# A change to a kernel

A Trainium2 kernel in raw Bass. Each change is traced through the code before it is run; then its result is given, and at the end why.

## The reference

~~~python
import numpy as np
import jax
import jax.numpy as jnp
def _softmax(x, axis=-1):
    return jax.nn.softmax(x, axis=axis)
def _gelu(x):
    return jax.nn.gelu(x, approximate=True)
def _silu(x):
    return jax.nn.silu(x)
def _sigmoid(x):
    return jax.nn.sigmoid(x)
def _layernorm(x, axis=-1, eps=1e-05):
    m = jnp.mean(x, axis=axis, keepdims=True)
    v = jnp.var(x, axis=axis, keepdims=True)
    return (x - m) / jnp.sqrt(v + eps)
def _scatter_add(tgt, idx, src, axis=0):
    return tgt.at[idx].add(src)
def _segment_sum(src, seg, n):
    return jax.ops.segment_sum(src, seg, n)
kernel_name = 'mk_adaln_d1_jaxref_r8_2d99ca'
def setup_inputs(seed: int=0):
    np.random.seed(seed)
    _w = jnp.asarray
    def _L0_attn_setup():
        import jax, jax.numpy as jnp
        import numpy as np
        B, S, D = (2, 256, 128)
        H = 16
        DK = 128
        DV = 128
        EPS = 1e-05
        key = jax.random.key(seed)
        k1, k2, k3, k4 = jax.random.split(key, 4)
        x = jax.random.normal(k1, (B, S, D), dtype=jnp.float32)
        Wq = jax.random.normal(k2, (DK, D), dtype=jnp.float32) * 0.02
        Wk = jax.random.normal(k3, (DK, D), dtype=jnp.float32) * 0.02
        Wv = jax.random.normal(k4, (DV, D), dtype=jnp.float32) * 0.02
        return {'x': x, 'Wq': Wq, 'Wk': Wk, 'Wv': Wv}
    _L0_attn_in = _L0_attn_setup()
    def _L0_ffn_setup():
        import jax, jax.numpy as jnp
        import numpy as np
        B, S, D, H, E, K = (2, 256, 128, 256, 8, 2)
        key = jax.random.key(seed)
        ks = jax.random.split(key, 8)
        s_in = 1.0 / np.sqrt(D)
        s_hid = 1.0 / np.sqrt(H)
        return {'x': jax.random.normal(ks[0], (B, S, D), dtype=jnp.float32), 'w1': jax.random.normal(ks[1], (E, D, H), dtype=jnp.float32) * s_in, 'b1': jax.random.normal(ks[2], (E, H), dtype=jnp.float32) * 0.01, 'w2': jax.random.normal(ks[3], (E, D, H), dtype=jnp.float32) * s_in, 'b2': jax.random.normal(ks[4], (E, H), dtype=jnp.float32) * 0.01, 'w3': jax.random.normal(ks[5], (E, H, D), dtype=jnp.float32) * s_hid, 'b3': jax.random.normal(ks[6], (E, D), dtype=jnp.float32) * 0.01, 'gate_w': jax.random.normal(ks[7], (D, E), dtype=jnp.float32) * s_in}
    _L0_ffn_in = _L0_ffn_setup()
    _L0_c = _w((lambda *s: np.random.randn(*s).astype(np.float32) * 0.05)(16, 128))
    _L0_wmod = _w((lambda *s: np.random.randn(*s).astype(np.float32) * 0.05)(128, 6 * 128) * 128 ** (-0.5))
    _d = {'L0_attn_x': _L0_attn_in['x'], 'L0_attn_Wq': _L0_attn_in['Wq'], 'L0_attn_Wk': _L0_attn_in['Wk'], 'L0_attn_Wv': _L0_attn_in['Wv'], 'L0_ffn_w1': _L0_ffn_in['w1'], 'L0_ffn_b1': _L0_ffn_in['b1'], 'L0_ffn_w2': _L0_ffn_in['w2'], 'L0_ffn_b2': _L0_ffn_in['b2'], 'L0_ffn_w3': _L0_ffn_in['w3'], 'L0_ffn_b3': _L0_ffn_in['b3'], 'L0_ffn_gate_w': _L0_ffn_in['gate_w'], 'L0_c': _L0_c, 'L0_wmod': _L0_wmod}
    _x0 = _d['L0_attn_x']
    _d['L0_attn_x'] = jax.random.normal(jax.random.fold_in(jax.random.key(seed), 1), (16, 512, 128), dtype=_x0.dtype)
    del _x0
    return _d
def reference(L0_attn_x, L0_attn_Wq, L0_attn_Wk, L0_attn_Wv, L0_ffn_w1, L0_ffn_b1, L0_ffn_w2, L0_ffn_b2, L0_ffn_w3, L0_ffn_b3, L0_ffn_gate_w, L0_c, L0_wmod):
    def _L0_attn_ref(x, Wq, Wk, Wv):
        import jax, jax.numpy as jnp
        import numpy as np
        B, S, D = (2, 256, 128)
        H = 16
        DK = 128
        DV = 128
        EPS = 1e-05
        b, s, d = x.shape
        dkh = DK // H
        dvh = DV // H
        Q = (x @ Wq.T).reshape(H, b, s, dkh)
        K = (x @ Wk.T).reshape(H, b, s, dkh)
        V = (x @ Wv.T).reshape(H, b, s, dvh)
        scores = jnp.einsum('hbqd,hbkd->hbqk', Q, K)
        atten = jax.nn.softmax(scores, axis=-1)
        out = jnp.einsum('hbqk,hbkd->hbqd', atten, V).reshape(b, s, -1)
        y = out + x
        mu = jnp.mean(y, axis=(1, 2), keepdims=True)
        var = jnp.var(y, axis=(1, 2), keepdims=True)
        return (y - mu) / jnp.sqrt(var + EPS)
    def _L0_ffn_ref(x, w1, b1, w2, b2, w3, b3, gate_w):
        import jax, jax.numpy as jnp
        import numpy as np
        B, S, D, H, E, K = (2, 256, 128, 256, 8, 2)
        logits = jnp.einsum('bsd,de->bse', x, gate_w)
        top_vals, top_idx = jax.lax.top_k(logits, K)
        gate_scores = jax.nn.softmax(top_vals, axis=-1)
        onehot = jax.nn.one_hot(top_idx, E, dtype=x.dtype)
        w_dense = jnp.einsum('bsk,bske->bse', gate_scores, onehot)
        h = jax.nn.silu(jnp.einsum('bsd,edh->ebsh', x, w1) + b1[:, None, None, :]) * (jnp.einsum('bsd,edh->ebsh', x, w2) + b2[:, None, None, :])
        expert_out = jnp.einsum('ebsh,ehd->ebsd', h, w3) + b3[:, None, None, :]
        return jnp.einsum('ebsd,bse->bsd', expert_out, w_dense)
    x = L0_attn_x
    mod = (_silu(L0_c) @ L0_wmod).reshape(L0_c.shape[0], 6, 1, -1)
    sa, ca, ga, sb, cb, gb = (mod[:, 0], mod[:, 1], mod[:, 2], mod[:, 3], mod[:, 4], mod[:, 5])
    ga = (2 * (ga >= 0) - 1) * jnp.maximum(jnp.abs(ga), 0.25)
    gb = (2 * (gb >= 0) - 1) * jnp.maximum(jnp.abs(gb), 0.25)
    h = _layernorm(x, axis=-1) * (1 + ca) + sa
    x = x + ga * _L0_attn_ref(h, L0_attn_Wq, L0_attn_Wk, L0_attn_Wv)
    h = _layernorm(x, axis=-1) * (1 + cb) + sb
    x = x + gb * _L0_ffn_ref(h, L0_ffn_w1, L0_ffn_b1, L0_ffn_w2, L0_ffn_b2, L0_ffn_w3, L0_ffn_b3, L0_ffn_gate_w)
    return x
_drawn_inputs = setup_inputs
def setup_inputs(seed=0):
    import zlib
    import numpy as np
    out = dict(_drawn_inputs(seed))
    spreads = {}
    factors = {'L0_attn_Wq': 8.0,
     'L0_attn_Wk': 8.0,
     'L0_attn_Wv': 8.0,
     'L0_ffn_b1': 50.381,
     'L0_ffn_b2': 53.035,
     'L0_ffn_b3': 30.673}
    for name, (base, spread) in spreads.items():
        noise = np.random.default_rng([zlib.crc32(name.encode()), seed]).standard_normal(out[name].shape)
        drawn = base * np.exp(spread * noise) if base else spread * noise
        out[name] = jnp.asarray(drawn.astype(out[name].dtype))
    for name, factor in factors.items():
        out[name] = (out[name] * factor).astype(out[name].dtype)
    return out
~~~

## The kernel

This version passes the check below. Parts that the changes do not touch are left out, as marked.

~~~python
from contextlib import ExitStack
import numpy as np
import concourse.bass as bass
from concourse import mybir
F32 = mybir.dt.float32
BF16 = mybir.dt.bfloat16
F32R = mybir.dt.float32r
U32 = mybir.dt.uint32
I32 = mybir.dt.int32
ALU = mybir.AluOpType
ACT = mybir.ActivationFunctionType
AX_X = mybir.AxisListType.X
P = 128
NB, S, D = 16, 512, 128
HEADS, DK = 16, 8
G = D // DK
TOK = S // HEADS
PARTS = 3
ROWS = PARTS * PARTS * DK
MROW = 96
QUADS = 16
STEPS = 4 * QUADS
LAG = 9
RELAYS_AHEAD = [(r, half) for r in range(10, QUADS) for half in range(1 + r % 2)]
RELAYS_LATE = [(r, half) for r in range(5) for half in range(1 + r % 2)]
TT = S // P
E, HID = 8, 256
HC = HID // P
EPS = 1e-5
DMA = 16
def misc_uses(b):
    uses = [
        (1, "max_rows", b - 1, 3), (2, "x_turn", b + 1, 0), (3, "q", b + 1, 0), (4, "mean", b - 2, 0),
        (5, "max_rows", b, 0), (6, "k", b + 1, 0), (7, "v", b + 1, 0), (8, "var", b - 2, 0),
        (9, "max_rows", b, 1), (11, "z_turn", b - 2, 0), (13, "max_rows", b, 2),
    ]
    return [u for u in uses if 0 <= u[2] < NB]
# ... lines 38 to 42 left out
MISC = misc_table()
MISC_PER_STAGE = len(misc_uses(5))
def misc_index(what, b, g=0):
    if isinstance(b, int):
        return MISC[(what, b, g)]
    return (b - 5) * MISC_PER_STAGE + MISC[(what, 5, g)]
def build(nc, x, wqT, wkT, wvT, w1, b1T, w2, b2T, w3, b3, gate_w, cT, wmod, out):
    ctx = ExitStack()
    with ctx:
        def sb(name, shape, dt=F32):
            return ctx.enter_context(nc.sbuf_tensor(name, shape, dt))
        def sem(name):
            return ctx.enter_context(nc.semaphore(name))
        def dram(name, shape, dt=F32):
            return nc.dram_tensor(name, shape, dt, kind="Internal").ap()
        q_dram = dram("q_dram", [PARTS, DK, G, S], BF16)
        k_dram = dram("k_dram", [PARTS, DK, G, S], BF16)
        v_dram = dram("v_dram", [S, D])
        h_dram = dram("h_dram", [NB, D, S])
        o_dram = dram("o_dram", [2, DK + 1, G, S])
# ... lines 63 to 73 left out
        w1_sb = sb("w1_sb", [P, E, HID])
        w2_sb = sb("w2_sb", [P, E, HID])
# ... lines 76 to 84 left out
        mod_abs = sb("mod_abs", [P, 2, NB])
        mod_sign = sb("mod_sign", [P, 2, NB])
        gb_rows = sb("gb_rows", [NB, D])
        k_land = sb("k_land", [P, G, S], BF16)
        v_land = sb("v_land", [P, HEADS * 4, DK])
        Vt = sb("Vt", [P, 2, HEADS * 4, 2 * DK])
        probs = sb("probs", [P, 8, S])
# ... lines 92 to 104 left out
        q_parts = sb("q_parts", [P, PARTS, S], BF16)
        k_parts = sb("k_parts", [P, PARTS, S], BF16)
# ... lines 107 to 144 left out
        pick = sb("pick", [P, 2, TT, E])
        w_dense = [sb(f"w_dense{i}", [P, TT, 32]) for i in range(2)]
        w_rows = [sb(f"w_rows{i}", [P, P]) for i in range(2)]
        with ExitStack() as attention:
            def sb_attention(name, shape):
                return attention.enter_context(nc.sbuf_tensor(name, shape, BF16))
            Qt0 = sb_attention("Qt0", [P, HEADS, S])
            Kt0 = sb_attention("Kt0", [P, HEADS, S])
            q_land = sb_attention("q_land", [P, G, S])
            Qt = [Qt0, sb_attention("Qt1", [P, HEADS, S])]
            Kt = [Kt0, sb_attention("Kt1", [P, HEADS, S])]
        hidden = [sb(f"hidden{i}", [P, S])[:] for i in range(4)]
        gate_act = sb("gate_act", [P, HC, S])
        acc = sb("acc", [P, 2, TT, D])
        x2 = sb("x2", [P, 2, TT, D])
        y_out = sb("y_out", [P, 2, TT, D])
        h2T = [sb(f"h2T{i}", [P, S])[:] for i in range(2)]
        f_norm = sb("f_norm", [P, TT, D])
        h_parts = [[sb(f"h_part{i}{j}", [P, S], F32R)[:] for j in range(2)] for i in range(2)]
        w1_parts = sb("w1_parts", [P, 2, E, HID], F32R)
        w2_parts = sb("w2_parts", [P, 2, E, HID], F32R)
        bank = [ctx.enter_context(nc.psum_tensor(f"bank{i}", [P, S], F32)) for i in range(8)]
        score_a = bank[0:3]
        score_b = bank[3:6]
        pv_bank = bank[6]
# ... lines 170 to 173 left out
        def front_bank(b):
            return score_a[0] if isinstance(b, int) and b == 0 else misc
# ... lines 176 to 178 left out
        s_expert_w = sem("s_expert_w")
        s_const = sem("s_const")
        s_clear = sem("s_clear")
        s_c_silu = sem("s_c_silu")
        s_mod_mm = sem("s_mod_mm")
        s_mod_chain = sem("s_mod_chain")
        s_mod = sem("s_mod")
# ... lines 186 to 194 left out
        s_x_rstd = sem("s_x_rstd")
# ... lines 196 to 199 left out
        s_split_k = [sem(f"s_split_k{i}") for i in range(4)]
        s_q_stored = sem("s_q_stored")
        s_k_stored = sem("s_k_stored")
        s_v_stored = sem("s_v_stored")
        s_q_landed = sem("s_q_landed")
        s_k_landed = sem("s_k_landed")
        s_q_relaid = sem("s_q_relaid")
        s_k_relaid = sem("s_k_relaid")
        s_v_relaid = sem("s_v_relaid")
        s_v_loaded = sem("s_v_loaded")
        s_a = sem("s_a")
# ... lines 211 to 213 left out
        s_b = sem("s_b")
# ... lines 215 to 230 left out
        s_y_rstd = sem("s_y_rstd")
# ... lines 232 to 235 left out
        s_w_first = sem("s_w_first")
        s_w_rest = sem("s_w_rest")
# ... lines 238 to 263 left out
        def over_stages(eng, stage):
            stage(0, 0)
            stage(1, 1)
            with eng.Fori(1, NB // 2 - 1, 1) as i:
                stage(2 * i, 0)
                stage(2 * i + 1, 1)
            for b in range(NB - 2, NB + 1):
                stage(b, b % 2)
        def b_is(b, n):
            return isinstance(b, int) and b == n
        def has(b, first, last):
            return not isinstance(b, int) or first <= b <= last
        def later(b, n=1):
            return not isinstance(b, int) or b >= n
        N_CONST = 11
        def wait_apart(eng, semaphore, value):
            if isinstance(value, bass.RuntimeValue):
                value = eng.to_reg(value)
            eng.wait_ge(s_const, N_CONST)
            eng.wait_ge(semaphore, value)
        def split(eng, src, rest, parts, done, k):
            eng.tensor_copy(parts[:, 0], src).then_inc(done[0], 1)
            eng.wait_ge(done[0], k + 1)
            eng.tensor_tensor(rest, src, parts[:, 0], ALU.subtract).then_inc(done[1], 1)
            wait_apart(eng, done[1], k + 1)
            eng.tensor_copy(parts[:, 1], rest).then_inc(done[2], 1)
            eng.wait_ge(done[2], k + 1)
            eng.tensor_tensor(parts[:, 2], rest, parts[:, 1], ALU.subtract).then_inc(done[3], 1)
        def relay_k(eng, par, g):
            eng.tensor_copy(
                Kt[par][:].rearrange("p n q -> p (n q)").bitcast(I32)
                .rearrange("p (n g s) -> p n g s", n=HEADS, g=G)[:, 4 * g:4 * g + 4],
                k_land[:].rearrange("p g s -> p (g s)").bitcast(I32)
                .rearrange("p (g n s) -> p n g s", n=HEADS, g=G)[:, 4 * g:4 * g + 4]).then_inc(s_k_relaid, 1)
        @block.sync
        def _(sp):
            for dst, src in (
# ... lines 301 to 304 left out
            def x_load(b):
                if later(b):
                    wait_apart(sp, s_x_norm, TT * b)
                sp.dma_start(x_in[:], x[b].rearrange("(t p) c -> p t c", p=P)).then_inc(s_x_in, DMA)
            def front_store(b, what):
                if what == "x_turn":
                    wait_apart(sp, s_misc_read, misc_index("x_turn", b) + 1)
                    sp.dma_start(h_dram[b], hT[:]).then_inc(s_h_stored, DMA)
                if what == "q":
                    sp.wait_ge(s_split_q[3], b + 1)
                    for i in range(PARTS):
                        sp.dma_start(q_dram[i].rearrange("d g s -> g d s"), q_parts[:, i]).then_inc(s_q_stored, DMA)
                if what == "k":
                    sp.wait_ge(s_split_k[3], b + 1)
                    for i in range(PARTS):
                        sp.dma_start(k_dram[i].rearrange("d g s -> g d s"), k_parts[:, i]).then_inc(s_k_stored, DMA)
                if what == "v":
                    sp.wait_ge(s_misc_read, misc_index("v", b) + 1)
                    sp.dma_start(v_dram.rearrange("(t p) c -> p t c", p=P), v_f[:]).then_inc(s_v_stored, DMA)
            def q_load(b):
                if later(b):
                    wait_apart(sp, s_q_relaid, HEADS * b)
                sp.wait_ge(s_q_stored, (b + 1) * PARTS * DMA)
                for i in range(PARTS):
                    row = i * PARTS * DK
                    sp.dma_start(q_land[row:row + PARTS * DK],
                                 q_dram[i:i + 1].rearrange("i d g s -> i d (g s)").broadcast_to([PARTS, DK, G * S]))\
                        .then_inc(s_q_landed, DMA)
            def k_load(b):
                if later(b):
                    wait_apart(sp, s_k_relaid, 4 * b)
                sp.wait_ge(s_k_stored, (b + 1) * PARTS * DMA)
                for i in range(PARTS):
                    row = i * PARTS * DK
                    sp.dma_start(k_land[row:row + PARTS * DK], k_dram.rearrange("j d g s -> (j d) g s"))\
                        .then_inc(s_k_landed, DMA)
            def v_load(b):
                if later(b):
                    wait_apart(sp, s_v_relaid, b)
                sp.wait_ge(s_v_stored, (b + 1) * DMA)
                for g in range(4):
                    sp.dma_start(
                        v_land[32 * g:32 * g + TOK].rearrange("p (n i) d -> p n (i d)", n=HEADS),
                        v_dram.rearrange("(n p) (g w) -> g p n w", p=TOK, g=4)[g]).then_inc(s_v_loaded, DMA)
            def max_move(b, par, g):
                sp.wait_ge(s_misc_read, misc_index("max_rows", b, g) + 1)
                for i in range(PARTS):
                    sp.dma_start(Qt[par][MROW + i:MROW + i + 1, 4 * g:4 * g + 4]
                                 .rearrange("o h (c p) -> o (h c) p", p=P), max_rows[16 * i:16 * i + 16])\
                        .then_inc(s_max_moved, DMA)
            def o_store(b, par, g):
                sp.wait_ge(s_o, 4 * b + g + 1)
                for h in range(4):
                    sp.dma_start(
                        o_dram[par, :, :, P * g + TOK * h:P * g + TOK * h + TOK],
                        o_sb[32 * h:32 * h + DK + 1, g % 2, :].rearrange("d (g s) -> d g s", s=TOK))\
                        .then_inc(s_o_stored[g % 2], DMA)
# ... lines 362 to 391 left out
            def stage(b, par):
# ... lines 393 to 409 left out
                    o_store(b - 1, 1 - par, 2)
                if has(b, 0, NB - 2):
                    front_store(b + 1, "q")
                    q_load(b + 1)
                    front_store(b + 1, "v")
                if has(b, 0, NB - 1):
                    max_move(b, par, 1)
                if has(b, 0, NB - 2):
                    front_store(b + 1, "k")
                    k_load(b + 1)
                if has(b, 1, NB):
                    o_store(b - 1, 1 - par, 3)
                if has(b, 0, NB - 2):
# ... lines 423 to 448 left out
            front_store(0, "x_turn")
            x_load(1)
            sp.wait_ge(s_clear, 4)
            front_store(0, "q")
            front_store(0, "k")
            q_load(0)
            k_load(0)
            front_store(0, "v")
            v_load(0)
            over_stages(sp, stage)
# ... lines 459 to 473 left out
        def _(pool):
# ... lines 475 to 488 left out
            def split_q(b):
                wait_apart(pool, s_misc_read, misc_index("q", b) + 1)
                if later(b):
                    wait_apart(pool, s_q_stored, b * PARTS * DMA)
                split(pool, q_f[:], q_rest[:], q_parts, s_split_q, b)
# ... lines 494 to 498 left out
            def split_max(b, g):
                gg = 4 * b + g
                pool.wait_ge(s_max, (gg + 1) * 16)
                if g or later(b):
                    pb, pg = (b, g - 1) if g else (b - 1, 3)
                    wait_apart(pool, s_misc_full, misc_index("max_rows", pb, pg) + 1)
                split(pool, neg_max[:, g % 2], max_rest[:], max_parts, s_split_max, gg)
            def keys(b, par, g):
                wait_apart(pool, s_k_landed, (b + 1) * PARTS * DMA)
                if g == 0 and later(b, 2):
                    wait_apart(pool, s_b, (b - 1) * STEPS)
                relay_k(pool, par, g)
            def relay_v(b, par):
                wait_apart(pool, s_v_loaded, (b + 1) * 4 * DMA)
                if later(b, 2):
                    wait_apart(pool, s_pv, (b - 1) * QUADS)
                pool.tensor_copy(Vt[:, par, :, 0:DK], v_land[:]).then_inc(s_v_relaid, 1)
            def x_power(b):
                pool.wait_ge(s_x_ve, b + 1)
                pool.tensor_tensor(x_rstd[:], x_ve[:], neg_half[:], ALU.pow).then_inc(s_x_rstd, 1)
            def y_power(b):
                pool.wait_ge(s_misc_read, misc_index("var", b) + 1)
                pool.tensor_tensor(y_rstd[:], y_ve[:], neg_half[:, 0:1], ALU.pow).then_inc(s_y_rstd, 1)
            def add_h(b):
                pool.wait_ge(s_back, (b + 1) * 3 * DMA)
                pool.tensor_tensor(attn[:], num[:], den_inv[:], ALU.mult).then_inc(s_attn, 1)
                pool.wait_ge(s_attn, b + 1)
                if later(b):
                    pool.wait_ge(s_z, b)
                pool.tensor_tensor(y[:], attn[:], h_back[:], ALU.add).then_inc(s_y, 1)
            def f_power(b):
                pool.wait_ge(s_f_ve, b + 1)
                pool.tensor_tensor(f_rstd[:], f_ve[:], neg_half[:], ALU.pow).then_inc(s_f_rstd, 1)
            def stage(b, par):
# ... lines 533 to 538 left out
                if has(b, 2, NB + 1):
                    add_h(b - 2)
                if has(b, 0, NB - 1):
                    keys(b, par, 2)
                    keys(b, par, 3)
                    split_max(b, 0)
                if has(b, 0, NB - 2):
                    split_q(b + 1)
# ... lines 547 to 550 left out
                    split_k(b + 1)
                if has(b, 2, NB + 1):
                    y_power(b - 2)
                if has(b, 0, NB - 1):
                    split_max(b, 2)
                if has(b, 0, NB - 2):
                    keys(b + 1, 1 - par, 0)
                    keys(b + 1, 1 - par, 1)
            x_power(0)
            pool.wait_ge(s_split_k[3], 1)
            pool.wait_ge(s_split_q[3], 1)
            pool.wait_ge(s_k_relaid, 2)
            over_stages(pool, stage)
            add_h(NB - 1)
            f_power(1)
            y_power(NB - 1)
            with pool.Fori(2, NB, 1) as b:
                f_power(b)
        @block.vector
        def _(dve):
            def clear(t):
                dve.memset(t[:].rearrange("p g s -> p (g s)").bitcast(I32), 0).then_inc(s_clear, 1)
            clear(q_land)
            link_count = [0]
            def link(ins):
                link_count[0] += 1
                ins.then_inc(s_mod_chain, 1)
                dve.wait_ge(s_mod_chain, link_count[0])
# ... lines 579 to 590 left out
            def aggregate(st, mv, ve, k, s_st, s_mv, s_ve):
                wait_apart(dve, s_st, TT * (k + 1))
                for t in range(TT):
                    dve.bn_aggr(mv[:, t], st[:, t]).then_inc(s_mv, 1)
                dve.wait_ge(s_mv, TT * (k + 1))
                dve.tensor_scalar(ve[:], mv[:, :, 1], EPS, None, ALU.add).then_inc(s_ve, 1)
# ... lines 597 to 604 left out
            def front_stats(b, tiles):
                if tiles[0] == 0:
                    dve.wait_ge(s_x_in, (b + 1) * DMA)
                for t in tiles:
                    dve.bn_stats(x_stats[:, t], x_in[:, t]).then_inc(s_x_stats, 1)
            def front_norm(b, tiles):
                if tiles[0] == 0:
                    dve.wait_ge(s_x_rstd, b + 1)
                    shift_of(x_mv, x_rstd, x_shift, b, s_x_shift)
                    if later(b):
                        dve.wait_ge(s_misc_full, misc_index("x_turn", b - 1) + 1)
                normalise(x_in, x_norm, x_rstd, x_shift, tiles, s_x_norm)
# ... lines 617 to 735 left out
            front_stats(0, range(TT))
            aggregate(x_stats, x_mv, x_ve, 0, s_x_stats, s_x_mv, s_x_ve)
            front_norm(0, range(TT))
            clear(k_land)
            dve.memset(pv_bank[:], 0.0).then_inc(s_clear, 1)
            dve.wait_ge(s_clear, 2)
            dve.memset(k_land[MROW:MROW + PARTS], 1.0).then_inc(s_clear, 1)
            dve.wait_ge(s_misc_read, misc_index("q", 0) + 1)
            split(dve, q_f[:], q_rest[:], q_parts, s_split_q, 0)
            dve.wait_ge(s_misc_read, misc_index("k", 0) + 1)
            split(dve, k_f[:], k_rest[:], k_parts, s_split_k, 0)
            front_stats(1, range(TT))
            dve.wait_ge(s_k_landed, PARTS * DMA)
            relay_k(dve, 0, 0)
            relay_k(dve, 0, 1)
            over_stages(dve, stage)
            for e in range(0, E, 2):
                for k, (w, parts) in enumerate(((w1_sb, w1_parts), (w2_sb, w2_parts))):
                    dve.wait_ge(s_w_first, e + k + 1)
                    dve.tensor_tensor(parts[:, 1, e:e + 2], w[:, e:e + 2], parts[:, 0, e:e + 2].bitcast(F32),
                                      ALU.subtract).then_inc(s_w_rest, 1)
            def expert(b, par, e):
                for c in range(HC):
                    u = (b * E + e) * HC + c
                    slot = HC * (e % 2) + c
                    dve.wait_ge(s_act, u + 1)
                    if e >= 2 or later(b):
                        dve.wait_ge(s_down, b * E + e - 1)
                    dve.scalar_tensor_tensor(hidden[slot], up_bank[2 * c + 1][:], b2_sb[:, c, e:e + 1],
                                             gate_act[:, c], ALU.add, ALU.mult).then_inc(s_hid, 1)
# ... lines 766 to 786 left out
            def end_piece(e):
                steps = {0: end_inv, 2: end_stats, 4: end_dev, 6: end_var, 7: end_z, E: end_x2}
                if e in steps:
                    steps[e](NB - 1)
            def f_batch(b, par, ahead):
                for e in range(E):
                    expert(b, par, e)
                    if e:
                        add_expert(b, par, e - 1)
                    if b_is(b, 0):
                        end_piece(e)
                    if ahead:
                        f_piece(b + 1, 1 - par, e)
                add_expert(b, par, E - 1)
                finish(b, par)
                if b_is(b, 0):
                    end_piece(E)
# ... lines 804 to 811 left out
        def _(act):
# ... lines 813 to 815 left out
            def evacuate(what, b, g=0):
                act.wait_ge(s_misc_full, misc_index(what, b, g) + 1)
                if what == "x_turn":
                    if later(b):
                        act.wait_ge(s_h_stored, b * DMA)
                    ins = act.activation(hT[:], misc[:], ACT.Identity, bias=mod[:, 0, bass.ds(b, 1)],
                                         scale=mod[:, 1, bass.ds(b, 1)])
                if what == "q":
                    if later(b):
                        act.wait_ge(s_split_q[1], b)
                    ins = act.activation(q_f[:], misc[:], ACT.Copy)
                if what == "k":
                    if later(b):
                        act.wait_ge(s_split_k[1], b)
                    ins = act.activation(k_f[:], misc[:], ACT.Copy)
                if what == "v":
                    if later(b):
                        act.wait_ge(s_v_stored, b * DMA)
                    ins = act.activation(v_f[:].rearrange("p t c -> p (t c)"), misc[:], ACT.Copy)
                if what == "max_rows":
                    if g or later(b):
                        act.wait_ge(s_max_moved, (4 * b + g) * PARTS * DMA)
                    ins = act.activation(max_rows[:], misc_bf[0:PARTS * 16, 0:P], ACT.Copy)
                ins.then_inc(s_misc_read, 1)
            def exps(b, j, middle):
                if j >= 2 or later(b):
                    act.wait_ge(s_pv, b * QUADS + j - 1)
                for h in range(4):
                    n = b * STEPS + 4 * j + h
                    act.wait_ge(s_b, n + 1)
                    act.activation(probs[:, 4 * (j % 2) + h], score_b[(4 * j + h) % 3][:], ACT.Exp).then_inc(s_exp, 1)
                    if h == 1:
                        middle()
            def relay_q(b, par, n):
                act.wait_ge(s_q_landed, (b + 1) * PARTS * DMA)
                if n == 0 and later(b, 2):
                    act.wait_ge(s_b, (b - 1) * STEPS)
                act.activation(Qt[par][:, n].rearrange("p (g s) -> p g s", g=G),
                               q_land[:, :, TOK * n:TOK * n + TOK], ACT.Copy).then_inc(s_q_relaid, 1)
            def copy_o(b, g):
                act.wait_ge(s_pv, b * QUADS + 4 * g + 4)
                if g >= 2 or later(b):
                    act.wait_ge(s_o_stored[g % 2], (2 * b + g // 2) * 4 * DMA)
                act.activation(o_sb[:, g % 2], pv_bank[:], ACT.Copy).then_inc(s_o, 1)
            def f_piece(b, par, e):
                if e == 2:
                    act.wait_ge(s_f_full, 4 * b + 1)
                    act.activation(h2T[par], front_bank(b)[:], ACT.Identity, bias=mod[:, 3, bass.ds(b, 1)],
                                   scale=mod[:, 4, bass.ds(b, 1)])
                    act.activation(h_parts[par][0], front_bank(b)[:], ACT.Identity, bias=mod[:, 3, bass.ds(b, 1)],
                                   scale=mod[:, 4, bass.ds(b, 1)]).then_inc(s_f_read, 1)
                if e == 4:
                    act.wait_ge(s_gap, b + 1)
                    if later(b):
                        act.wait_ge(s_score, 2 * b)
                    act.activation(top_tanh[:], top_gap[:], ACT.Tanh, scale=0.5).then_inc(s_tanh, 1)
                if e == 5:
                    act.wait_ge(s_f_full, 4 * b + 3)
                    act.activation(w_rows[par][:], front_bank(b)[:, 0:P], ACT.Copy).then_inc(s_f_read, 1)
            def stage(b, par):
                def relay(r, half):
                    if (r, half) in RELAYS_LATE and has(b, 0, NB - 1):
                        relay_q(b, par, len(RELAYS_AHEAD) + RELAYS_LATE.index((r, half)))
                    if (r, half) in RELAYS_AHEAD and has(b, 0, NB - 2):
                        relay_q(b + 1, 1 - par, RELAYS_AHEAD.index((r, half)))
                for r in range(QUADS):
                    middle = lambda: relay(r, 0)
                    if r < LAG and has(b, 1, NB):
                        exps(b - 1, r + QUADS - LAG, middle)
                    elif r >= LAG and has(b, 0, NB - 1):
                        exps(b, r - LAG, middle)
                    else:
                        middle()
                    if r <= LAG and (r + QUADS - LAG) % 4 == 0 and has(b, 1, NB):
                        copy_o(b - 1, (r + QUADS - LAG) // 4 - 1)
                    if r == LAG + 4 and has(b, 0, NB - 1):
                        copy_o(b, 0)
                    for q, what, db, g in misc_uses(5):
                        if q == r and what in ("x_turn", "q", "k", "v", "max_rows"):
                            if has(b, max(0, 5 - db), NB - 1 + 5 - db):
                                evacuate(what, b + (db - 5), g)
                    relay(r, 1)
                    if b_is(b, NB) and 1 <= r <= E:
                        f_piece(0, 0, r - 1)
            for what in ("x_turn", "q", "k", "v"):
                evacuate(what, 0)
            for k in range(len(RELAYS_AHEAD)):
                relay_q(0, 0, k)
            over_stages(act, stage)
            act.wait_ge(s_expert_w, (4 + HC + TT) * DMA)
            act.wait_ge(s_b, NB * STEPS)
            for e in range(0, E, 2):
                for w, parts in ((w1_sb, w1_parts), (w2_sb, w2_parts)):
                    act.activation(parts[:, 0, e:e + 2], w[:, e:e + 2], ACT.Copy).then_inc(s_w_first, 1)
            def expert(b, par, e):
                for c in range(HC):
                    u = (b * E + e) * HC + c
                    act.wait_ge(s_up, u + 1)
                    if e or later(b):
                        act.wait_ge(s_hid, u - 1)
                    act.activation(gate_act[:, c], up_bank[2 * c][:], ACT.Silu, bias=b1_sb[:, c, e:e + 1])\
                        .then_inc(s_act, 1)
            def f_batch(b, par, ahead):
                for e in range(E):
                    expert(b, par, e)
                    if ahead:
                        f_piece(b + 1, 1 - par, e)
# ... lines 923 to 930 left out
        def _(pe):
# ... lines 932 to 974 left out
            def pass_a(b, par, r, h):
                n, c = 4 * (r // 4) + h, r % 4
                m = b * STEPS + 4 * r + h
                if r % 4 == 0 and h == 0:
                    pe.wait_ge(s_q_relaid, HEADS * b + r + 4)
                    pe.wait_ge(s_k_relaid, 4 * b + r // 4 + 1)
                s = 4 * r + h
                if s >= 3:
                    pe.wait_ge(s_max, m - 2)
                elif s == 0 and later(b):
                    pe.wait_ge(s_max, m)
                pe.matmul(score_a[s % 3][:], Qt[par][:, n, P * c:P * c + P], Kt[par][:, n],
                          start=True, stop=True).then_inc(s_a, 1)
# ... lines 988 to 1060 left out
            def expert(b, par, e):
                if e == 0:
                    pe.wait_ge(s_h_rest, b + 1)
                for c in range(HC):
                    u = (b * E + e) * HC + c
                    if e or later(b):
                        pe.wait_ge(s_hid, u - 1)
                    for k, w in enumerate((w1_parts, w2_parts)):
                        for i, j in ((0, 0), (0, 1), (1, 0)):
                            ins = pe.matmul(up_bank[2 * c + k][:], w[:, i, e, P * c:P * c + P], h_parts[par][j],
                                            start=(i + j == 0), stop=(i == 1))
                    ins.then_inc(s_up, 1)
            def down(b, par, e):
                w = b * E + e
                pe.wait_ge(s_hid, HC * (w + 1))
                if e >= 2 or later(b):
                    pe.wait_ge(s_acc, w - 1)
                for t in range(TT):
                    for c in range(HC):
                        ins = pe.matmul(down_bank[e % 2][:, P * t:P * t + P],
                                        hidden[HC * (e % 2) + c][:, P * t:P * t + P], w3_sb[:, e, c],
                                        start=(c == 0), stop=(c == HC - 1))
                ins.then_inc(s_down, 1)
            def end_piece(e):
                if e == 3:
                    pe.wait_ge(s_o, 4 * NB)
                    fill("mean", NB - 1)
                if e == 5:
                    fill("var", NB - 1)
                if e == E:
                    fill("z_turn", NB - 1)
            def f_batch(b, par, ahead):
                for e in range(E):
                    if b_is(b, 0) and e % 2 == 0:
                        pe.wait_ge(s_w_rest, e + 2)
                    expert(b, par, e)
                    if e:
                        down(b, par, e - 1)
                    if b_is(b, 0):
                        end_piece(e)
                    if ahead:
                        f_piece(b + 1, 1 - par, e)
                down(b, par, E - 1)
                if b_is(b, 0):
                    end_piece(E)
            pe.wait_ge(s_expert_w, (4 + HC + TT) * DMA)
            pe.wait_ge(s_exp, NB * STEPS)
            pe.wait_ge(s_f_read, 4)
            f_batch(0, 0, True)
            f_batch(1, 1, True)
# ... lines 1111 to 1115 left out
def kernel(**inputs):
# ... lines 1117 to 1128 left out
    args = {n[3:]: nc.dram_tensor(n, v.shape, F32, kind="ExternalInput").ap() for n, v in laid.items()}
    args["out"] = nc.dram_tensor("out", (NB, S, D), F32, kind="ExternalOutput").ap()
# ... lines 1131 to 1133 left out
~~~

## The check

Each version is built for the chip and then run in the instruction-level simulator with its race detector on. The run must end, and the outputs must be finite and agree with the reference within bounds. A version can fail by a data race, a semaphore race, a deadlock, NaN or inf, wrong values, a read of memory that it has not written, or a refusal by the build. The simulator fills memory that was never written with NaN and refuses most reads of bytes that still belong to an earlier tile.

## Change 1, to the kernel above

~~~diff
--- before.py
+++ after.py
@@ -21,12 +21,11 @@
 QUADS = 16
 STEPS = 4 * QUADS
 LAG = 9
-RELAYS_AHEAD = [(r, half) for r in range(10, QUADS) for half in range(1 + r % 2)]
-RELAYS_LATE = [(r, half) for r in range(5) for half in range(1 + r % 2)]
 TT = S // P
 E, HID = 8, 256
 HC = HID // P
 EPS = 1e-5
+TWO_ONES = 0x3F803F80
 DMA = 16
 def misc_uses(b):
     uses = [
@@ -55,8 +54,8 @@
             return ctx.enter_context(nc.semaphore(name))
         def dram(name, shape, dt=F32):
             return nc.dram_tensor(name, shape, dt, kind="Internal").ap()
-        q_dram = dram("q_dram", [PARTS, DK, G, S], BF16)
-        k_dram = dram("k_dram", [PARTS, DK, G, S], BF16)
+        q_dram = dram("q_dram", [PARTS, DK, HEADS, G, TOK], BF16)
+        k_dram = dram("k_dram", [PARTS, DK, HEADS, G, TOK], BF16)
         v_dram = dram("v_dram", [S, D])
         h_dram = dram("h_dram", [NB, D, S])
         o_dram = dram("o_dram", [2, DK + 1, G, S])
@@ -85,7 +84,6 @@
         mod_abs = sb("mod_abs", [P, 2, NB])
         mod_sign = sb("mod_sign", [P, 2, NB])
         gb_rows = sb("gb_rows", [NB, D])
-        k_land = sb("k_land", [P, G, S], BF16)
         v_land = sb("v_land", [P, HEADS * 4, DK])
         Vt = sb("Vt", [P, 2, HEADS * 4, 2 * DK])
         probs = sb("probs", [P, 8, S])
@@ -145,24 +143,23 @@
         pick = sb("pick", [P, 2, TT, E])
         w_dense = [sb(f"w_dense{i}", [P, TT, 32]) for i in range(2)]
         w_rows = [sb(f"w_rows{i}", [P, P]) for i in range(2)]
+        w1_parts = sb("w1_parts", [P, 2, E, HID], F32R)
+        w2_parts = sb("w2_parts", [P, 2, E, HID], F32R)
         with ExitStack() as attention:
             def sb_attention(name, shape):
                 return attention.enter_context(nc.sbuf_tensor(name, shape, BF16))
             Qt0 = sb_attention("Qt0", [P, HEADS, S])
             Kt0 = sb_attention("Kt0", [P, HEADS, S])
-            q_land = sb_attention("q_land", [P, G, S])
             Qt = [Qt0, sb_attention("Qt1", [P, HEADS, S])]
             Kt = [Kt0, sb_attention("Kt1", [P, HEADS, S])]
         hidden = [sb(f"hidden{i}", [P, S])[:] for i in range(4)]
         gate_act = sb("gate_act", [P, HC, S])
         acc = sb("acc", [P, 2, TT, D])
         x2 = sb("x2", [P, 2, TT, D])
-        y_out = sb("y_out", [P, 2, TT, D])
         h2T = [sb(f"h2T{i}", [P, S])[:] for i in range(2)]
         f_norm = sb("f_norm", [P, TT, D])
         h_parts = [[sb(f"h_part{i}{j}", [P, S], F32R)[:] for j in range(2)] for i in range(2)]
-        w1_parts = sb("w1_parts", [P, 2, E, HID], F32R)
-        w2_parts = sb("w2_parts", [P, 2, E, HID], F32R)
+        y_out = sb("y_out", [P, 2, TT, D])
         bank = [ctx.enter_context(nc.psum_tensor(f"bank{i}", [P, S], F32)) for i in range(8)]
         score_a = bank[0:3]
         score_b = bank[3:6]
@@ -179,6 +176,7 @@
         s_expert_w = sem("s_expert_w")
         s_const = sem("s_const")
         s_clear = sem("s_clear")
+        s_clear_odd = sem("s_clear_odd")
         s_c_silu = sem("s_c_silu")
         s_mod_mm = sem("s_mod_mm")
         s_mod_chain = sem("s_mod_chain")
@@ -203,8 +201,6 @@
         s_v_stored = sem("s_v_stored")
         s_q_landed = sem("s_q_landed")
         s_k_landed = sem("s_k_landed")
-        s_q_relaid = sem("s_q_relaid")
-        s_k_relaid = sem("s_k_relaid")
         s_v_relaid = sem("s_v_relaid")
         s_v_loaded = sem("s_v_loaded")
         s_a = sem("s_a")
@@ -289,12 +285,14 @@
             eng.tensor_copy(parts[:, 1], rest).then_inc(done[2], 1)
             eng.wait_ge(done[2], k + 1)
             eng.tensor_tensor(parts[:, 2], rest, parts[:, 1], ALU.subtract).then_inc(done[3], 1)
-        def relay_k(eng, par, g):
-            eng.tensor_copy(
-                Kt[par][:].rearrange("p n q -> p (n q)").bitcast(I32)
-                .rearrange("p (n g s) -> p n g s", n=HEADS, g=G)[:, 4 * g:4 * g + 4],
-                k_land[:].rearrange("p g s -> p (g s)").bitcast(I32)
-                .rearrange("p (g n s) -> p n g s", n=HEADS, g=G)[:, 4 * g:4 * g + 4]).then_inc(s_k_relaid, 1)
+        def clear_rows(eng, par, done):
+            def rows(t, first, count):
+                return t[par][first:first + count].rearrange("p n q -> p (n q)").bitcast(I32)
+            eng.memset(rows(Kt, 64, P - 64), 0).then_inc(done, 1)
+            eng.wait_ge(done, 1)
+            eng.memset(rows(Kt, MROW, PARTS), TWO_ONES).then_inc(done, 1)
+            eng.wait_ge(done, 2)
+            eng.memset(rows(Qt, 64, P - 64), 0).then_inc(done, 1)
         @block.sync
         def _(sp):
             for dst, src in (
@@ -313,31 +311,31 @@
                 if what == "q":
                     sp.wait_ge(s_split_q[3], b + 1)
                     for i in range(PARTS):
-                        sp.dma_start(q_dram[i].rearrange("d g s -> g d s"), q_parts[:, i]).then_inc(s_q_stored, DMA)
+                        sp.dma_start(q_dram[i].rearrange("d n g s -> g d n s"),
+                                     q_parts[:, i].rearrange("c (n s) -> c n s", s=TOK)).then_inc(s_q_stored, DMA)
                 if what == "k":
                     sp.wait_ge(s_split_k[3], b + 1)
                     for i in range(PARTS):
-                        sp.dma_start(k_dram[i].rearrange("d g s -> g d s"), k_parts[:, i]).then_inc(s_k_stored, DMA)
+                        sp.dma_start(k_dram[i].rearrange("d n g s -> g d n s"),
+                                     k_parts[:, i].rearrange("c (n s) -> c n s", s=TOK)).then_inc(s_k_stored, DMA)
                 if what == "v":
                     sp.wait_ge(s_misc_read, misc_index("v", b) + 1)
                     sp.dma_start(v_dram.rearrange("(t p) c -> p t c", p=P), v_f[:]).then_inc(s_v_stored, DMA)
-            def q_load(b):
-                if later(b):
-                    wait_apart(sp, s_q_relaid, HEADS * b)
+            def q_load(b, par):
+                if later(b, 2):
+                    wait_apart(sp, s_b, (b - 1) * STEPS)
                 sp.wait_ge(s_q_stored, (b + 1) * PARTS * DMA)
                 for i in range(PARTS):
                     row = i * PARTS * DK
-                    sp.dma_start(q_land[row:row + PARTS * DK],
-                                 q_dram[i:i + 1].rearrange("i d g s -> i d (g s)").broadcast_to([PARTS, DK, G * S]))\
-                        .then_inc(s_q_landed, DMA)
-            def k_load(b):
-                if later(b):
-                    wait_apart(sp, s_k_relaid, 4 * b)
+                    sp.dma_start(Qt[par][row:row + PARTS * DK].rearrange("r n q -> r (n q)"),
+                                 q_dram[i:i + 1].rearrange("i d n g s -> i d (n g s)")
+                                 .broadcast_to([PARTS, DK, HEADS * S])).then_inc(s_q_landed, DMA)
+            def k_load(b, par):
                 sp.wait_ge(s_k_stored, (b + 1) * PARTS * DMA)
                 for i in range(PARTS):
                     row = i * PARTS * DK
-                    sp.dma_start(k_land[row:row + PARTS * DK], k_dram.rearrange("j d g s -> (j d) g s"))\
-                        .then_inc(s_k_landed, DMA)
+                    sp.dma_start(Kt[par][row:row + PARTS * DK].rearrange("r n q -> r (n q)"),
+                                 k_dram.rearrange("j d n g s -> (j d) (n g s)")).then_inc(s_k_landed, DMA)
             def v_load(b):
                 if later(b):
                     wait_apart(sp, s_v_relaid, b)
@@ -410,13 +408,13 @@
                     o_store(b - 1, 1 - par, 2)
                 if has(b, 0, NB - 2):
                     front_store(b + 1, "q")
-                    q_load(b + 1)
+                    q_load(b + 1, 1 - par)
                     front_store(b + 1, "v")
                 if has(b, 0, NB - 1):
                     max_move(b, par, 1)
                 if has(b, 0, NB - 2):
                     front_store(b + 1, "k")
-                    k_load(b + 1)
+                    k_load(b + 1, 1 - par)
                 if has(b, 1, NB):
                     o_store(b - 1, 1 - par, 3)
                 if has(b, 0, NB - 2):
@@ -449,10 +447,11 @@
             front_store(0, "x_turn")
             x_load(1)
             sp.wait_ge(s_clear, 4)
+            sp.wait_ge(s_clear_odd, 3)
             front_store(0, "q")
             front_store(0, "k")
-            q_load(0)
-            k_load(0)
+            q_load(0, 0)
+            k_load(0, 0)
             front_store(0, "v")
             v_load(0)
             over_stages(sp, stage)
@@ -503,11 +502,6 @@
                     pb, pg = (b, g - 1) if g else (b - 1, 3)
                     wait_apart(pool, s_misc_full, misc_index("max_rows", pb, pg) + 1)
                 split(pool, neg_max[:, g % 2], max_rest[:], max_parts, s_split_max, gg)
-            def keys(b, par, g):
-                wait_apart(pool, s_k_landed, (b + 1) * PARTS * DMA)
-                if g == 0 and later(b, 2):
-                    wait_apart(pool, s_b, (b - 1) * STEPS)
-                relay_k(pool, par, g)
             def relay_v(b, par):
                 wait_apart(pool, s_v_loaded, (b + 1) * 4 * DMA)
                 if later(b, 2):
@@ -539,8 +533,6 @@
                 if has(b, 2, NB + 1):
                     add_h(b - 2)
                 if has(b, 0, NB - 1):
-                    keys(b, par, 2)
-                    keys(b, par, 3)
                     split_max(b, 0)
                 if has(b, 0, NB - 2):
                     split_q(b + 1)
@@ -553,13 +545,12 @@
                     y_power(b - 2)
                 if has(b, 0, NB - 1):
                     split_max(b, 2)
-                if has(b, 0, NB - 2):
-                    keys(b + 1, 1 - par, 0)
-                    keys(b + 1, 1 - par, 1)
             x_power(0)
+            pool.wait_ge(s_x_rstd, 1)
+            clear_rows(pool, 1, s_clear_odd)
+            pool.wait_ge(s_clear_odd, 3)
             pool.wait_ge(s_split_k[3], 1)
             pool.wait_ge(s_split_q[3], 1)
-            pool.wait_ge(s_k_relaid, 2)
             over_stages(pool, stage)
             add_h(NB - 1)
             f_power(1)
@@ -568,9 +559,8 @@
                 f_power(b)
         @block.vector
         def _(dve):
-            def clear(t):
-                dve.memset(t[:].rearrange("p g s -> p (g s)").bitcast(I32), 0).then_inc(s_clear, 1)
-            clear(q_land)
+            clear_rows(dve, 0, s_clear)
+            dve.memset(pv_bank[:], 0.0).then_inc(s_clear, 1)
             link_count = [0]
             def link(ins):
                 link_count[0] += 1
@@ -736,24 +726,15 @@
             front_stats(0, range(TT))
             aggregate(x_stats, x_mv, x_ve, 0, s_x_stats, s_x_mv, s_x_ve)
             front_norm(0, range(TT))
-            clear(k_land)
-            dve.memset(pv_bank[:], 0.0).then_inc(s_clear, 1)
-            dve.wait_ge(s_clear, 2)
-            dve.memset(k_land[MROW:MROW + PARTS], 1.0).then_inc(s_clear, 1)
             dve.wait_ge(s_misc_read, misc_index("q", 0) + 1)
             split(dve, q_f[:], q_rest[:], q_parts, s_split_q, 0)
             dve.wait_ge(s_misc_read, misc_index("k", 0) + 1)
             split(dve, k_f[:], k_rest[:], k_parts, s_split_k, 0)
             front_stats(1, range(TT))
-            dve.wait_ge(s_k_landed, PARTS * DMA)
-            relay_k(dve, 0, 0)
-            relay_k(dve, 0, 1)
+            for k, (w, parts) in enumerate(((w1_sb, w1_parts), (w2_sb, w2_parts))):
+                dve.wait_ge(s_w_first, k + 1)
+                dve.tensor_tensor(parts[:, 1], w[:], parts[:, 0].bitcast(F32), ALU.subtract).then_inc(s_w_rest, 1)
             over_stages(dve, stage)
-            for e in range(0, E, 2):
-                for k, (w, parts) in enumerate(((w1_sb, w1_parts), (w2_sb, w2_parts))):
-                    dve.wait_ge(s_w_first, e + k + 1)
-                    dve.tensor_tensor(parts[:, 1, e:e + 2], w[:, e:e + 2], parts[:, 0, e:e + 2].bitcast(F32),
-                                      ALU.subtract).then_inc(s_w_rest, 1)
             def expert(b, par, e):
                 for c in range(HC):
                     u = (b * E + e) * HC + c
@@ -837,21 +818,13 @@
                         act.wait_ge(s_max_moved, (4 * b + g) * PARTS * DMA)
                     ins = act.activation(max_rows[:], misc_bf[0:PARTS * 16, 0:P], ACT.Copy)
                 ins.then_inc(s_misc_read, 1)
-            def exps(b, j, middle):
+            def exps(b, j):
                 if j >= 2 or later(b):
                     act.wait_ge(s_pv, b * QUADS + j - 1)
                 for h in range(4):
                     n = b * STEPS + 4 * j + h
                     act.wait_ge(s_b, n + 1)
                     act.activation(probs[:, 4 * (j % 2) + h], score_b[(4 * j + h) % 3][:], ACT.Exp).then_inc(s_exp, 1)
-                    if h == 1:
-                        middle()
-            def relay_q(b, par, n):
-                act.wait_ge(s_q_landed, (b + 1) * PARTS * DMA)
-                if n == 0 and later(b, 2):
-                    act.wait_ge(s_b, (b - 1) * STEPS)
-                act.activation(Qt[par][:, n].rearrange("p (g s) -> p g s", g=G),
-                               q_land[:, :, TOK * n:TOK * n + TOK], ACT.Copy).then_inc(s_q_relaid, 1)
             def copy_o(b, g):
                 act.wait_ge(s_pv, b * QUADS + 4 * g + 4)
                 if g >= 2 or later(b):
@@ -873,19 +846,11 @@
                     act.wait_ge(s_f_full, 4 * b + 3)
                     act.activation(w_rows[par][:], front_bank(b)[:, 0:P], ACT.Copy).then_inc(s_f_read, 1)
             def stage(b, par):
-                def relay(r, half):
-                    if (r, half) in RELAYS_LATE and has(b, 0, NB - 1):
-                        relay_q(b, par, len(RELAYS_AHEAD) + RELAYS_LATE.index((r, half)))
-                    if (r, half) in RELAYS_AHEAD and has(b, 0, NB - 2):
-                        relay_q(b + 1, 1 - par, RELAYS_AHEAD.index((r, half)))
                 for r in range(QUADS):
-                    middle = lambda: relay(r, 0)
                     if r < LAG and has(b, 1, NB):
-                        exps(b - 1, r + QUADS - LAG, middle)
+                        exps(b - 1, r + QUADS - LAG)
                     elif r >= LAG and has(b, 0, NB - 1):
-                        exps(b, r - LAG, middle)
-                    else:
-                        middle()
+                        exps(b, r - LAG)
                     if r <= LAG and (r + QUADS - LAG) % 4 == 0 and has(b, 1, NB):
                         copy_o(b - 1, (r + QUADS - LAG) // 4 - 1)
                     if r == LAG + 4 and has(b, 0, NB - 1):
@@ -894,19 +859,14 @@
                         if q == r and what in ("x_turn", "q", "k", "v", "max_rows"):
                             if has(b, max(0, 5 - db), NB - 1 + 5 - db):
                                 evacuate(what, b + (db - 5), g)
-                    relay(r, 1)
                     if b_is(b, NB) and 1 <= r <= E:
                         f_piece(0, 0, r - 1)
             for what in ("x_turn", "q", "k", "v"):
                 evacuate(what, 0)
-            for k in range(len(RELAYS_AHEAD)):
-                relay_q(0, 0, k)
+            act.wait_ge(s_expert_w, (4 + HC + TT) * DMA)
+            for w, parts in ((w1_sb, w1_parts), (w2_sb, w2_parts)):
+                act.activation(parts[:, 0], w[:], ACT.Copy).then_inc(s_w_first, 1)
             over_stages(act, stage)
-            act.wait_ge(s_expert_w, (4 + HC + TT) * DMA)
-            act.wait_ge(s_b, NB * STEPS)
-            for e in range(0, E, 2):
-                for w, parts in ((w1_sb, w1_parts), (w2_sb, w2_parts)):
-                    act.activation(parts[:, 0, e:e + 2], w[:, e:e + 2], ACT.Copy).then_inc(s_w_first, 1)
             def expert(b, par, e):
                 for c in range(HC):
                     u = (b * E + e) * HC + c
@@ -975,9 +935,9 @@
             def pass_a(b, par, r, h):
                 n, c = 4 * (r // 4) + h, r % 4
                 m = b * STEPS + 4 * r + h
-                if r % 4 == 0 and h == 0:
-                    pe.wait_ge(s_q_relaid, HEADS * b + r + 4)
-                    pe.wait_ge(s_k_relaid, 4 * b + r // 4 + 1)
+                if r + h == 0:
+                    pe.wait_ge(s_q_landed, (b + 1) * PARTS * DMA)
+                    pe.wait_ge(s_k_landed, (b + 1) * PARTS * DMA)
                 s = 4 * r + h
                 if s >= 3:
                     pe.wait_ge(s_max, m - 2)
@@ -1091,8 +1051,6 @@
                     fill("z_turn", NB - 1)
             def f_batch(b, par, ahead):
                 for e in range(E):
-                    if b_is(b, 0) and e % 2 == 0:
-                        pe.wait_ge(s_w_rest, e + 2)
                     expert(b, par, e)
                     if e:
                         down(b, par, e - 1)
@@ -1104,6 +1062,7 @@
                 if b_is(b, 0):
                     end_piece(E)
             pe.wait_ge(s_expert_w, (4 + HC + TT) * DMA)
+            pe.wait_ge(s_w_rest, 2)
             pe.wait_ge(s_exp, NB * STEPS)
             pe.wait_ge(s_f_read, 4)
             f_batch(0, 0, True)
~~~

### Trace

1. Hunks in order.
- Relay lists removed; `TWO_ONES` added.
- `q_dram`, `k_dram` become [3, 8, 16, 16, 32] bf16.
- `k_land`, `q_land` removed; `w1_parts`, `w2_parts` allocated before the attention scope; `y_out` allocated last.
- `s_clear_odd` added; `s_q_relaid`, `s_k_relaid` removed.
- `relay_k` replaced by `clear_rows`: memsets on partitions 64..127 of `Kt[par]`, `Qt[par]`.
- `front_store` patterns change; `q_load`, `k_load` write `Qt[par]`, `Kt[par]` directly.
- SP prologue waits `s_clear_odd >= 3`.
- Pool: `keys` removed, `clear_rows(pool, 1, ...)` added.
- DVE: `clear_rows(dve, 0, ...)` first; weight split moved before the stages.
- ACT: `relay_q` removed; weight copy moved before the stages.
- PE: `pass_a` waits on the landed semaphores; one `s_w_rest >= 2` wait.

2. Layout. `q_parts[:, i]` is [128 channels, 512 tokens]; channel c = 8g + d, token = 32n + s. The destination `g d n s` has 16·8·16·32 = 65,536 elements, equal to the source. Is the load order the old relay's? The old relay put `q_land[p, g, 32n + s]` at `Qt[p, n, 32g + s]`. The new row is `(n g s)`, offset 512n + 32g + s, the same place, with 16·16·32 = 8192 = `HEADS * S`. K matches likewise, rows `(j d)`.

3. DMA legality. The store's contiguous run is 32 bf16 = 64 B: 128·16 = 2048 descriptors per DMA, far below the 65,535 per engine limit in the Trainium skill, "DMA: Bandwidth & Descriptors". The SBUF side keeps partitions in dim 0 and each destination element is named once. No cast occurs. Loads move 24 rows of 16 KiB, with the broadcast on the source side only.

4. Rows read by the matmul. `pass_a` reads all 128 partitions. Rows 0..71 come from the loads (row = 0, 24, 48). Rows 64..127 come from the memsets, for both parities. `TWO_ONES` is two bf16 1.0 values in `Kt` rows 96..98, start partition 96. 0x3F803F80 is positive and fits I32. Rows 64..71 are written twice: memset, then DMA. SP waits `s_clear >= 4` and `s_clear_odd >= 3` before any load. On DVE, `s_clear` gets 3 from `clear_rows` and 1 from the `pv_bank` memset, so 4 means all. Within `clear_rows` the ones wait for `done >= 1`, and the `Qt` memset waits for 2, so each value has a single meaning. A wait on `s_clear` at another value could sit in left-out lines; this is not visible.

5. Do rows 96..98 of `Qt` disturb pass A? Before, `relay_q` copied all 128 partitions, so those rows were zero again for each batch. Now `max_move` writes them and nothing resets them. From b = 2, pass A sees the negated maxima of batch b − 2 times the ones in `Kt`: score s − m_old per query row. If pass A's maximum is taken of that, the new rows hold −(max s − m_old), and pass B computes s − max s + m_old. The row peak is exp(m_old) in place of 1. Softmax is invariant under a per-row shift, provided the exponent stays finite and nonzero.

6. Size of that shift. Let M_b be the true row maximum and R_b the stored row. R_0 = −M_0; R_2 = −(M_2 + R_0) = M_0 − M_2; the peak in pass B is M_b + R_b = −R_{b−2}. So the peaks are M_0 at b = 2, M_2 − M_0 at b = 4, M_4 − M_2 + M_0 at b = 6, up to seven terms at b = 14. Weights have deviation 0.16, so Q and K entries have deviation 0.16·√128 ≈ 1.8 and variance 3.3. A score has deviation √8·3.3 ≈ 9.3; per row it is |q|·1.8 with |q| ≈ 5 ± 1.3. The maximum over 512 keys is about 3 deviations or somewhat more: M ≈ 28 ± 8, with extremes near 60 to 65 among 8192 rows per batch.

7. Overflow? fp32 `Exp` overflows above 88.7. With seven terms the mean is 28 and the deviation 8·√7 ≈ 21: 88 lies 2.9 deviations out, about 0.2 % of rows. Batches 14 and 15 hold 16,384 rows, so tens of rows overflow. With five terms (b = 10, 11) the deviation is 18, 3.4 out, still a few rows. Inf in `probs` then gives inf/inf, and the batch-wide normalisation spreads it. This holds only if pass A's slice includes rows 96..98: `Qt[par][:, n, P * c:P * c + P]` and `Kt[par][:, n]` do take all partitions, and `Kt`'s ones were present before as well, through `k_land`. `maxima`, `pass_b` and `values` are left out; the printed `exps` has no bias or clamp.

8. Is `max_move` ordered against pass A reads of the same rows? `max_move(b, g)` waits for the `max_rows` evacuation, which follows `split_max`'s `s_max >= (gg + 1) * 16`, which follows pass A of heads 4g..4g+3. Against pass B of b − 2: `q_load(b)` earlier on SP waits `s_b >= (b − 1) * 64`. Against the memset: the SP prologue wait. Pass A of batch b reads rows written by `max_move(b − 2)`; pass B of b − 2 on PE needed those moves and precedes it. No race forms here.

9. Removed waits. `k_load` has no `s_b` wait of its own, but `q_load(b + 1)` precedes it on SP and blocks on `s_b >= 64b`. For b = 1 that is 64: pass B of batch 0 ends at r ≈ 8 of stage 1 with `LAG = 9`. Deadlock? It needs `max_move(0, 3)`, whose use is r = 1, before the "q" use at r = 3. `max_move(1, 1)` comes after and serves later steps. `o_store(b − 1, 2)` precedes. No cycle shows.

10. DRAM reuse. `front_store(b + 1, "q")` overwrites `q_dram`, which `q_load(b)` read. It is issued after `o_store(b − 1, ., 2)` in stage b; whether it is also after `max_move(b, 0)` depends on the left-out lines; r = 5 comes after r = 3, so this link is unsure. PE's "q" fill for b + 1 at r = 3 follows pass A r = 0, which waited `s_q_landed`, `s_k_landed >= 48(b + 1)`. Fill → evacuate → split → `s_split_q[3]` → store closes it. The same chain stops loads of b + 1 from filling the landed counts early: 48, 96, ..., 768 are exact.

11. Weights and aliasing. `w1_parts` now has its own space: 32 KiB added, against 16 + 16 KiB removed, so the peak is unchanged. ACT copies after `s_expert_w`; DVE waits 1, 2; PE waits 2. The FFN buffers total 8 + 4·4 + 2 + 8 + 4 = 38 KiB, over `Qt0`, `Kt0` and 6 KiB of `Qt1`. `h2T` and `h_parts`, written in stage 16, lie in `Kt0` (last read batch 14); `y_out` reaches `Qt1` and is written after attention.

12. Weighing. No race, deadlock or refusal shows in the printed lines. The stale maxima of steps 5 to 7 act on every schedule, and the estimate puts some late-batch rows past the `Exp` range. The forecast is inf or NaN.

Verdict before the run: it produces NaN or inf (chance of passing: 14 in 100).

### Result

The version produced NaN or inf.

~~~text
NonfiniteError: dt.float32@bank3_set:[[512, 128], [1, 512]]_acted has 2136 nonfinite elements, 3.25927734375%
~~~

## Trying a fix

Steps 5 to 7 found it. `bank3` is `score_b[0]`, the input of `Exp` in `exps`; 2136 of its 128 × 512 results (3.259 %) are nonfinite. Pass A must not multiply rows `MROW` to `MROW + 2`; bounding its contraction does this without another write or wait.

~~~diff
--- before.py
+++ after.py
@@ -944,5 +944,5 @@
                 elif s == 0 and later(b):
                     pe.wait_ge(s_max, m)
-                pe.matmul(score_a[s % 3][:], Qt[par][:, n, P * c:P * c + P], Kt[par][:, n],
+                pe.matmul(score_a[s % 3][:], Qt[par][0:MROW, n, P * c:P * c + P], Kt[par][0:MROW, n],
                           start=True, stop=True).then_inc(s_a, 1)
             def pass_b(b, par, j, h):
~~~

Both operands now stop at partition 95. Rows 0 to 71 hold the products and rows 72 to 95 are zero, so each maximum is that of the true scores, whatever `max_move` left two batches earlier. No count or space total changes. The risks are a refusal of a 96-row contraction and a fault in the last stage or the expert phase that the stop hid. Both look smaller than the fault removed. Chance of passing: 82 in 100.

The patched version passed the check.

The pass confirms that the stale rows reached pass A and were the fault: the two operand slices are all that changed. It does not show which batch overflowed first, and the patched version was not run on a chip. The patch cures the fault and gives up neither an overlap nor a part of the change. "Pass A must not multiply rows" is too strong: zeroing them before each batch would also serve.

## Why change 1 failed

The rule comes from the code: what pass A contracts beyond the loaded rows has to leave each row maximum right, or off by no more than the range of `Exp` can bear. Before the change `relay_q` supplied that, since it copied all partitions of the cleared `q_land` and so zeroed the three rows for each batch. Now `q_load` writes rows 0..71 only, and `clear_rows` runs once for each parity.

A chip would be harmed too (not run): the stale rows and the shifted exponent follow from the code's own data flow.

The trace in hindsight. Step 5 decided it. The recurrence of step 6 recounts correctly, with seven terms at batch 14.

Step 11 says "`h2T` and `h_parts` ... lie in `Kt0`". In its own allocation order, `h_parts` spans 26 to 34 KiB, so `h_parts[1][1]` lies in `Qt1`. The parity-0 buffers written in stage 16 do lie in `Kt0`.

Step 7's rate of "about 0.2 % of rows" was a statistical guess and is likely low: the nonfinite elements are 3.3 % of a single tile, so at least that share of the tile's queries overflowed, whichever axis `pass_b` puts them on.

Steps 5 to 8 rested on the left-out `maxima` and `pass_b`. The patched version leaves `k_load` and SP's `s_clear` wait as the change made them, and it passes the simulator.

To carry over. When a whole-tile copy into a reused matmul operand is replaced by a write over fewer partitions, list the rows the copy used to reset on every trip. Check whether another writer dirties them before the next matmul that contracts them and needs their old values.
